# A change to a kernel

A Trainium2 kernel in raw Bass for eight cores. Each change is traced through the code before it is run; then its result is given, and at the end why.

## The inputs

From the reference program:

~~~python
kernel_name = 'mk_sandwich_d1_jaxref_1024_fbf93a'
def setup_inputs(seed: int = 0):
    np.random.seed(seed)
    _w = jnp.asarray
    def _L0_attn_setup():
        import jax, jax.numpy as jnp
        import numpy as np
        SHIFTS = (-32, -16, -4, -1, 1, 4, 16, 32)
        LN_EPS = 1e-05
        key = jax.random.key(seed)
        k_x, k_g, k_v, k_gm, k_bt = jax.random.split(key, 5)
        B, L, D = (4, 4096, 1024)
        n = len(SHIFTS) + 1
        scale = 1.0 / np.sqrt(D)
        x = jax.random.normal(k_x, (B, L, D), dtype=jnp.float32)
        gate_W = jax.random.normal(k_g, (n * D, D), dtype=jnp.float32) * scale
        value_W = jax.random.normal(k_v, (D, D), dtype=jnp.float32) * scale
        gamma = jnp.ones((D,), dtype=jnp.float32)
        beta = jnp.zeros((D,), dtype=jnp.float32)
        return {'x': x, 'gate_W': gate_W, 'value_W': value_W, 'gamma': gamma, 'beta': beta}
    _L0_attn_in = _L0_attn_setup()
    def _L0_ffn_setup():
        import jax, jax.numpy as jnp
        import numpy as np
        B, S, D_MODEL, D_HIDDEN = (4, 2048, 1024, 4096)
        def act_quant(x):
            scale = 127.0 / jnp.clip(jnp.max(jnp.abs(x), axis=-1, keepdims=True), 1e-05)
            return jnp.clip(jnp.round(x * scale), -128, 127) / scale
        def weight_quant(w):
            scale = 1.0 / jnp.clip(jnp.mean(jnp.abs(w)), 1e-05)
            return jnp.clip(jnp.round(w * scale), -1, 1) / scale
        def bit_linear(x, w):
            xq = x + jax.lax.stop_gradient(act_quant(x) - x)
            wq = w + jax.lax.stop_gradient(weight_quant(w) - w)
            return jnp.einsum('bsd,hd->bsh', xq, wq)
        def depthwise_conv1d(x_bcl, w, b):
            y = jax.lax.conv_general_dilated(x_bcl, w, window_strides=(1,), padding=[(1, 1)], dimension_numbers=('NCH', 'OIH', 'NCH'), feature_group_count=x_bcl.shape[1])
            return y + b[None, :, None]
        key = jax.random.key(seed)
        ks = jax.random.split(key, 5)
        lim1 = 1.0 / np.sqrt(D_MODEL)
        lim2 = 1.0 / np.sqrt(D_HIDDEN)
        limc = 1.0 / np.sqrt(3.0)
        return {'x': jax.random.normal(ks[0], (B, S, D_MODEL), dtype=jnp.float32), 'w1': jax.random.uniform(ks[1], (D_HIDDEN, D_MODEL), jnp.float32, -lim1, lim1), 'conv_w': jax.random.uniform(ks[2], (D_HIDDEN, 1, 3), jnp.float32, -limc, limc), 'conv_b': jax.random.uniform(ks[3], (D_HIDDEN,), jnp.float32, -limc, limc), 'w2': jax.random.uniform(ks[4], (D_MODEL, D_HIDDEN), jnp.float32, -lim2, lim2)}
    _L0_ffn_in = _L0_ffn_setup()
    _d = {
        "L0_attn_x": _L0_attn_in["x"],
        "L0_attn_gate_W": _L0_attn_in["gate_W"],
        "L0_attn_value_W": _L0_attn_in["value_W"],
        "L0_attn_gamma": _L0_attn_in["gamma"],
        "L0_attn_beta": _L0_attn_in["beta"],
        "L0_ffn_w1": _L0_ffn_in["w1"],
        "L0_ffn_conv_w": _L0_ffn_in["conv_w"],
        "L0_ffn_conv_b": _L0_ffn_in["conv_b"],
        "L0_ffn_w2": _L0_ffn_in["w2"],
    }
    _x0 = _d["L0_attn_x"]
    _d["L0_attn_x"] = jax.random.normal(jax.random.fold_in(jax.random.key(seed), 1), (4, 8192, 1024), dtype=_x0.dtype)
    del _x0
    return _d
~~~

## The kernel

This version passes the check below. Parts that the changes do not touch are left out, as marked.

~~~python
import contextlib
import numpy as np
import ml_dtypes
import concourse.bass as bass
import concourse.mybir as mybir
from concourse.bass_utils import run_bass_kernel_spmd
F32 = mybir.dt.float32
BF16 = mybir.dt.bfloat16
I16 = mybir.dt.int16
U16 = mybir.dt.uint16
F8 = mybir.dt.float8e4
ALU = mybir.AluOpType
AF = mybir.ActivationFunctionType
AX = mybir.AxisListType
B, SEQ, D = 4, 8192, 1024
DC = D // 128
H = 4096
HC = H // 128
NJ = 9
SHIFTS = [0, -32, -16, -4, -1, 1, 4, 16, 32]
LN_EPS = 1e-5
MAGIC = 1.5 * 2.0 ** 23
CT = 4096
NT = CT // 128
XR = CT + 128
HALO = NT
KR = CT + 16
V_ORDER = [HALO] + list(range(NT))
NV = len(V_ORDER)
NSTART = 10
GROUPS = [list(range(8)) + [HALO]] + [list(range(8 * g, 8 * g + 8)) for g in range(1, 4)]
V_POS = [list(range(NSTART))] + [[8 * g + 2 + i for i in range(8) if 8 * g + 2 + i < NV] for g in range(1, 4)]
NU = 10 * len(GROUPS)
STEPS = []
USTART = []
V_STEP = {}
G_STEP = {}
G_NUM = []
_q0 = 0
for _g, _tiles in enumerate(GROUPS):
    USTART.append(len(STEPS))
    for _k in V_POS[_g]:
# ... lines 43 to 46 left out
        for _i, _t in enumerate(_tiles):
# ... lines 48 to 50 left out
    _q0 += len(_tiles)
NS = len(STEPS)
USTART.append(NS)
NG = len(G_NUM)
NQ = NV
CHAIN_TILE = [t for tiles in GROUPS for t in tiles]
CHAIN_OF = {t: q for q, t in enumerate(CHAIN_TILE)}
ADDS = []
for _s in G_NUM:
    ADDS.append((ADDS[-1] if ADDS else 0) + (1 if STEPS[_s][2] else 0))
NACC = 17
SPACE = 7
LAST = [max(n for n in range(NG) if STEPS[G_NUM[n]][5] == q) for q in range(NQ)]
CSTART = [G_STEP[STEPS[G_NUM[n]][1], NJ - 1, 0] + 2 + SPACE * STEPS[G_NUM[n]][3] for n in LAST]
CHAIN_AT = {c: q for q, c in enumerate(CSTART)}
C_SQ_A, C_D1, C_D2, C_SQ_B, C_RES, C_OUT, C_SQ, C_MAX, C_X3, C_K3, C_KOUT = 2, 4, 6, 9, 12, 14, 15, 17, 21, 23, 25
LN_AT = {}
for _g in range(1, 4):
    for _i, _k in enumerate(V_POS[_g]):
        LN_AT[USTART[10 * (_g - 1)] + (12 if _g == 1 else 6) + 8 * _i] = _k
NW = 64
NWF = 4
ABS_AT = {92 + 3 * c // 2: c for c in range(NW)}
T_TOT = max(ABS_AT) + 4
QUANT_AT = {T_TOT + 7 + 7 * c // 4: c for c in range(NW)}
T_QEND = max(QUANT_AT)
F0 = NS
PER = [384] * 10 + [256]
NP = len(PER)
PT0 = [384 * p for p in range(NP)]
NTT = [n // 128 for n in PER]
LAG = 2
W1T = HC * NP
FT = HC * (NP + LAG)
TAIL = 12
def y_done(p, tt):
    return HC * (p + LAG) + (HC * tt + HC - 1) // NTT[p]
Y_TILES = [(p, tt) for p in range(NP) for tt in range(NTT[p])]
Y_AT = {y_done(p, tt): y for y, (p, tt) in enumerate(Y_TILES)}
def build_program():
    nc = bass.Bass("TRN2", target_bir_lowering=False)
    stack = contextlib.ExitStack()
    x_d = nc.dram_tensor("x_tm", [XR, D], F32, kind="ExternalInput").ap()
    gate_d = nc.dram_tensor("gate_prep", [NJ, 128, DC, D], F32, kind="ExternalInput").ap()
    value_d = nc.dram_tensor("value_prep", [128, DC, D], F32, kind="ExternalInput").ap()
    w1_d = nc.dram_tensor("w1_prep", [HC, 128, D], F32, kind="ExternalInput").ap()
    w2_d = nc.dram_tensor("w2_prep", [HC, 128, D], F32, kind="ExternalInput").ap()
    convw_d = nc.dram_tensor("conv_prep", [128, 3 * HC], F32, kind="ExternalInput").ap()
    convb_d = nc.dram_tensor("convb_prep", [128, HC], F32, kind="ExternalInput").ap()
    gamma_d = nc.dram_tensor("gamma_prep", [128, D], F32, kind="ExternalInput").ap()
    beta_d = nc.dram_tensor("beta_prep", [128, D], F32, kind="ExternalInput").ap()
    identf_d = nc.dram_tensor("identf", [128, 128], F32, kind="ExternalInput").ap()
    identb_d = nc.dram_tensor("identb", [128, 128], BF16, kind="ExternalInput").ap()
    onesf_d = nc.dram_tensor("onesf", [128, 128], F32, kind="ExternalInput").ap()
    mask_d = nc.dram_tensor("mask", [2, 1], F32, kind="ExternalInput").ap()
    out_d = nc.dram_tensor("out_tm", [CT, D], F32, kind="ExternalOutput").ap()
    v_d = nc.dram_tensor("v_dram", [XR, D], BF16, kind="Internal").ap()
    x1_d = nc.dram_tensor("x1_dram", [NT, 128, D], BF16, kind="Internal").ap()
    vw_d = nc.dram_tensor("vw_dram", [128, DC, D], BF16, kind="Internal").ap()
    gw_d = nc.dram_tensor("gw_dram", [NJ, 128, DC, D], BF16, kind="Internal").ap()
    x2_d = nc.dram_tensor("x2_dram", [CT, D], F32, kind="Internal").ap()
    k3_d = nc.dram_tensor("k3_dram", [KR, D], BF16, kind="Internal").ap()
    m1_d = nc.dram_tensor("m1_dram", [128, HC, D // 2], BF16, kind="Internal").ap()
    m2_d = nc.dram_tensor("m2_dram", [128, HC, D // 2], BF16, kind="Internal").ap()
    top = [17408]
    def alloc(name, shape, dtype, at=None):
        off = top[0] if at is None else at
        t = nc.alloc_sbuf_tensor_at(name, shape, dtype, offset=off)
        end = off + ((int(np.prod(shape[1:])) * mybir.dt.size(dtype) + 31) & ~31)
        if at is None:
            top[0] = end
        return t, off
    identf, _ = alloc("identf_s", [128, 128], F32)
    identb, _ = alloc("identb_s", [128, 128], BF16)
    onesf, _ = alloc("onesf_s", [128, 128], F32)
    convw, _ = alloc("convw_s", [128, 3 * HC], F32)
    cw, _ = alloc("cw_s", [128, 3 * HC], F32)
    convb, _ = alloc("convb_s", [128, HC], F32)
    mask, _ = alloc("mask_s", [2, 1], F32)
    exps, _ = alloc("exps_s", [128, 12], F32)
    nhalf, half, mone, magic = (exps[:, 3 * i:3 * i + 3] for i in range(4))
    st6, _ = alloc("st6", [128, 4, 12], F32)
    mv_v, _ = alloc("mv_v", [128, NV, 2], F32)
    mv_y, _ = alloc("mv_y", [128, NT, 2], F32)
# ... lines 135 to 138 left out
    hmx, _ = alloc("hmx", [128, NP, 3], F32)
    hM, _ = alloc("hM", [128, NP, 3], F32)
    hR, _ = alloc("hR", [128, NP, 3], F32)
    hS, _ = alloc("hS", [128, NP, 3], F32)
    c2, _ = alloc("c2", [128, NP, 3], F32)
    wpart, _ = alloc("wpart", [128, NW], F32)
    wsum, _ = alloc("wsum", [128, 2], F32)
    wtot, _ = alloc("wtot", [128, 2], F32)
    wmean, _ = alloc("wmean", [128, 2], F32)
    ws, _ = alloc("ws", [128, 2], F32)
    wq2, _ = alloc("wq2", [128, 1], F32)
    gamma, _ = alloc("gamma_s", [128, D], F32)
    beta, _ = alloc("beta_s", [128, D], F32)
    wf, wf_off = alloc("wf", [128, NWF, D], F32)
    gate_t, gate_off = alloc("gate_t", [128, 2, DC, D], BF16)
    x1T, x1_off = alloc("x1T", [128, 9, DC, 128], BF16)
    wq8, _ = alloc("wq8", [128, 4, D], F8)
    xv, xv_off = alloc("xv", [128, D], F32)
    x1b, _ = alloc("x1b", [128, D], BF16)
    hx, _ = alloc("hx", [128, DC, 2], BF16)
    acc, acc_off = alloc("acc", [128, NACC, D], F32)
    top[0] += 2304
    vr, vr_off = alloc("vr", [128, 6, D], BF16)
    gr, _ = alloc("gr", [128, 3, D], BF16)
    pr, _ = alloc("pr", [128, 3, D], BF16)
    xt, _ = alloc("xt", [128, 2, D], F32)
    sq, _ = alloc("sq", [128, D], F32)
    kb, _ = alloc("kb", [128, 2, D], BF16)
    mfin, _ = alloc("mfin", [128, 384], BF16)
    diag, _ = alloc("diag", [128, 3, 128], F32)
    junk, _ = alloc("junk", [128, D], BF16)
    assert top[0] <= 229376, top[0]
    m1_t, _ = alloc("m1_t", [128, HC, D], F8, at=wf_off)
    m2_t, _ = alloc("m2_t", [128, HC, D], F8, at=gate_off + 16384)
# ... lines 173 to 177 left out
    yt, _ = alloc("yt", [128, 2, D], F32, at=acc_off + 14 * 4096)
    cv, _ = alloc("cv", [128, 4, 384], F32, at=xv_off)
    abt, _ = alloc("abt", [128, 4, 384], U16, at=x1_off + 8 * 2048)
    mt, _ = alloc("mt", [128, 4, 384], BF16, at=x1_off + 8 * 2048 + 3072)
    ps = nc.alloc_psum_tensor("ps", [128, 8, 512], F32)
    def semaphore(n):
        return stack.enter_context(nc.semaphore(n))
    def semaphores(n, k):
        return [semaphore(f"{n}{i}") for i in range(k)]
    s_const, s_kpad, s_m2l, s_xv, s_x1s, s_gmb = (semaphore(n) for n in ("const", "kpad", "m2l", "xv", "x1s", "gmb"))
    s_val, s_xld, s_x1t, s_vst = semaphores("val", 4), semaphores("xld", 6), semaphores("x1t", 9), semaphores("vst", 3)
    s_vld, s_gld, s_gst, s_gsw = semaphores("vld", 6), semaphores("gld", 2), semaphores("gst", 2), semaphores("gsw", 2)
    s_wld, s_wst, s_xt = semaphores("wld", NWF), semaphores("wst", 4), semaphores("xt", 2)
    s_x2st, s_kst, s_m1l, s_k3w = semaphores("x2st", NACC), semaphores("kst", 2), semaphores("m1l", 2), semaphores("k3w", 2)
    s_out = semaphores("outst", 2)
    s_mm, s_wtp, s_w1, s_mtr, s_sbc, s_wmm = (semaphore(n) for n in ("mm", "wtp", "w1", "mtr", "sbc", "wmm"))
    s_ev, s_sqa, s_sqb, s_sqr, s_x3, s_rnd, s_wab, s_wtc, s_wrnd, s_tap, s_silu, s_yev = (
        semaphore(n) for n in ("ev", "sqa", "sqb", "sqr", "x3", "rnd", "wab", "wtc", "wrnd", "tap", "silu", "yev"))
    s_x1b, s_mvv, s_hx, s_bn, s_prod, s_add, s_d1, s_d2, s_p3, s_mx, s_k3 = (
        semaphore(n) for n in ("x1b", "mvv", "hx", "bn", "prod", "add", "d1", "d2", "p3", "mx", "k3"))
    s_wsum, s_wcl, s_wq8, s_st1, s_st2, s_and, s_max, s_fold, s_hmx, s_diag, s_qi, s_qc, s_mvy, s_yad = (
        semaphore(n) for n in ("wsum", "wcl", "wq8", "st1", "st2", "and", "max", "fold", "hmx", "diag", "qi", "qc", "mvy", "yad"))
    s_ini, s_pl, s_rv, s_na, s_nb, s_nc, s_ra, s_rb, s_ab, s_wsc, s_hS, s_yab = (
        semaphore(n) for n in ("ini", "pl", "rv", "na", "nb", "nc", "ra", "rb", "ab", "wsc", "hS", "yab"))
    def v_rows(t):
        return [(16, 0, 48), (CT + 32, 48, 128)] if t == HALO else [(64 + 128 * t, 0, 128)]
    def tile_p(t):
        return 2 if t == HALO else 128
    def token_rows(ap, t, shift):
        if t == HALO:
            return ap[63 + shift:64 + CT + shift + 1:CT + 1, :]
        return ap[64 + 128 * t + shift:192 + 128 * t + shift, :]
    def x1_slot(k):
        return 8 if k == 0 else (k - 1) % 9
    def x1t_done(k):
        return 16 * len([r for r in range(k + 1) if x1_slot(r) == x1_slot(k)])
    def gate_stationary(t, kc):
        return hx[:, kc, :] if t == HALO else x1T[:, t % 9, kc, :]
    def w_chunk(c):
        return w1_d[c] if c < HC else w2_d[c - HC]
    def m_chunk(c):
        return m1_d[:, c, :] if c < HC else m2_d[:, c - HC, :]
    def wld_done(c, second):
        return 16 * (c // NWF + 1 + (NW // NWF if second else 0))
    def vst_done(k):
        n = [0, 0, 0]
        for r in range(k + 1):
            n[V_STEP[r] % 3] += 32 if r == 0 else 16
        return list(enumerate(n))
    def v_needed(t, j):
        if t == HALO:
            return 1 if SHIFTS[j] > 0 else 0
        if SHIFTS[j] == 0:
            return t + 1
        return t + 1 if SHIFTS[j] < 0 or t == NT - 1 else t + 2
    def x2st_done(q):
        return 16 * len([r for r in range(q + 1) if r % NACC == q % NACC and CHAIN_TILE[r] != HALO])
    with nc.Block() as block:
        @block.sync
        def _(E):
            for k in range(NSTART):
                E.wait_ge(s_x1b, k + 1)
                if k == 9:
                    E.wait_ge(s_mm, 1)
                    E.wait_ge(s_hx, 1)
                E.dma_start_transpose(out=x1T[:, x1_slot(k)], in_=pr[:, k % 3, :]).then_inc(s_x1t[x1_slot(k)], 16)
            for o, i in ((identf[:], identf_d), (identb[:], identb_d), (onesf[:], onesf_d), (convw[:], convw_d),
                         (convb[:], convb_d), (mask[:], mask_d)):
                E.dma_start(out=o, in_=i).then_inc(s_const, 16)
            stored = [-1]
            def load_v(s):
                if s < NS and STEPS[s][0] == "g":
                    _, _, j, _, t, _, n = STEPS[s]
                    if n >= 6:
                        E.wait_ge(s_prod, n - 5)
                    k = v_needed(t, j)
                    if k > stored[0]:
                        for slot, value in vst_done(k):
                            E.wait_ge(s_vst[slot], value)
                        stored[0] = k
                    E.dma_start(out=vr[0:tile_p(t), n % 6, :], in_=token_rows(v_d, t, SHIFTS[j])).then_inc(s_vld[n % 6], 16)
            for tick in range(5, F0 + FT + TAIL):
                load_v(tick + 5)
                for u in range(10, NU):
                    if tick == USTART[u - 1] + 1:
                        E.wait_ge(s_mm, USTART[u - 1])
                        if u < 12:
                            E.wait_ge(s_gst[u % 2], 16 * 5)
                        E.wait_ge(s_gst[(u % 10) % 2], 16 * ((u % 10) // 2 + 1))
                        E.dma_start(out=gate_t[:, u % 2], in_=vw_d if u % 10 == 0 else gw_d[u % 10 - 1]).then_inc(s_gld[u % 2], 16)
                k = LN_AT.get(tick + 5)
                if k is not None:
                    if k > NSTART:
                        E.wait_ge(s_x1b, k)
                    E.dma_start(out=xv[:], in_=token_rows(x_d, V_ORDER[k], 0)).then_inc(s_xv, 16)
                for g in range(1, 4):
                    for i, k in enumerate(V_POS[g]):
                        if tick == G_STEP[g - 1, NJ - 1, i] + 2:
                            E.wait_ge(s_mm, G_STEP[g - 1, NJ - 1, i] + 1)
                            E.wait_ge(s_x1s, 16 * (k - NSTART + 1))
                            E.dma_start_transpose(out=x1T[:, x1_slot(k)], in_=x1_d[V_ORDER[k]]).then_inc(s_x1t[x1_slot(k)], 16)
                if tick == 30:
                    E.dma_start(out=gamma[:], in_=gamma_d).then_inc(s_gmb, 16)
                    E.dma_start(out=beta[:], in_=beta_d).then_inc(s_gmb, 16)
                q = CHAIN_AT.get(tick)
                if q is not None:
                    t = CHAIN_TILE[q]
                    if q >= 2:
                        E.wait_ge(s_p3, q - 1)
                    E.dma_start(out=xt[0:tile_p(t), q % 2, :], in_=token_rows(x_d, t, 0)).then_inc(s_xt[q % 2], 16)
                c = ABS_AT.get(tick + 5)
                if c is not None:
# ... lines 290 to 299 left out
                for k in range(2):
                    if tick == (T_QEND + 9, USTART[NU - 1] + 1)[k]:
                        for s in range(4):
                            E.wait_ge(s_wst[s], 16 * (NW // 4))
                        if k:
                            E.wait_ge(s_mm, USTART[NU - 1])
                        E.dma_start(out=m1_t[:, 16 * k:16 * k + 16, :].bitcast(BF16), in_=m1_d[:, 16 * k:16 * k + 16, :]).then_inc(s_m1l[k], 16)
                if tick == NS + 1:
                    E.wait_ge(s_mm, NS)
                    E.dma_start(out=m2_t[:].bitcast(BF16), in_=m2_d).then_inc(s_m2l, 16)
                for p in range(NP):
                    if tick == (F0 - 12 if p == 0 else F0 + HC * (p - 1) + 2):
# ... lines 312 to 314 left out
                        E.wait_ge(s_kst[1], 16 * ((q + 1) // 2))
                        E.wait_ge(s_kpad, 16)
                        if p == 0:
                            for r in (23, 24):
                                E.wait_ge(s_x2st[r % NACC], x2st_done(r))
                            E.wait_ge(s_k3, 25)
                        elif p == 1:
# ... lines 322 to 327 left out
                if y is not None:
# ... lines 329 to 333 left out
                    if y == 0:
                        for r in range(NQ):
                            if CHAIN_TILE[r] != HALO and r + NACC >= NQ:
                                E.wait_ge(s_x2st[r % NACC], x2st_done(r))
                    E.dma_start(out=xt[:, e % 2, :], in_=x2_d[128 * y:128 * y + 128, :]).then_inc(s_xt[e % 2], 16)
            for s in range(2):
                E.wait_ge(s_out[s], 16 * (NT // 2))
        @block.gpsimd
        def _(E):
            made = [0]
            def step(instr):
                instr.then_inc(s_pl, 1)
                made[0] += 1
                E.wait_ge(s_pl, made[0])
            def deviation(k):
                E.wait_ge(s_mvv, k + 1)
                step(E.tensor_scalar(cols["t0"][:, k:k + 1], mv_v[:, k, 1:2], LN_EPS, None, ALU.add))
                E.tensor_tensor(cols["rv"][:, k:k + 1], cols["t0"][:, k:k + 1], nhalf[:, 0:1], ALU.pow).then_inc(s_rv, 1)
            for k in range(4):
                E.dma_start(out=gate_t[:, 0, 2 * k:2 * k + 2, :], in_=value_d[:, 2 * k:2 * k + 2, :]).then_inc(s_val[k], 16)
            E.memset(nhalf, -0.5)
            E.memset(half, 0.5)
            E.memset(mone, -1.0)
            E.memset(magic, MAGIC).then_inc(s_ini, 1)
            E.wait_ge(s_ini, 1)
            E.dma_start(out=gate_t[:, 1], in_=gate_d[0]).then_inc(s_gsw[1], 16)
            for k in range(NSTART):
                deviation(k)
            for tick in range(5, F0 + FT + TAIL):
                for u in range(2, 10):
                    if tick == max(USTART[u - 1] + 1, 5):
                        E.wait_ge(s_mm, USTART[u - 1])
                        E.wait_ge(s_gst[u % 2], 16 * (u // 2))
                        E.dma_start(out=gate_t[:, u % 2], in_=gate_d[u - 1]).then_inc(s_gsw[u % 2], 16)
                if tick == 20:
                    E.wait_ge(s_const, 16 * 6)
                k = LN_AT.get(tick - 1)
                if k is not None:
                    deviation(k)
                q = CHAIN_AT.get(tick)
                if q is not None:
                    P = tile_p(CHAIN_TILE[q])
# ... lines 376 to 378 left out
                if q is not None:
                    P = tile_p(CHAIN_TILE[q])
# ... lines 381 to 384 left out
                if q is not None:
                    P = tile_p(CHAIN_TILE[q])
# ... lines 387 to 389 left out
                if q is not None:
                    P = tile_p(CHAIN_TILE[q])
# ... lines 392 to 396 left out
                if q is not None:
                    P = tile_p(CHAIN_TILE[q])
# ... lines 399 to 401 left out
                if q is not None:
                    P = tile_p(CHAIN_TILE[q])
# ... lines 404 to 407 left out
                if q is not None:
                    P = tile_p(CHAIN_TILE[q])
# ... lines 410 to 447 left out
        def _(E):
            sets = [0]
            freed = {}
            def stats(src, P):
                s = sets[0]
                if s - 4 in freed:
                    E.wait_ge(*freed[s - 4])
                E.bn_stats(st6[0:P, s % 4, 0:6], src(0))
                E.bn_stats(st6[0:P, s % 4, 6:12], src(1)).then_inc(s_bn, 1)
                sets[0] += 1
                return s
            def aggr(s, out, P, sem, count):
                E.wait_ge(s_bn, s + 1)
                E.bn_aggr(out, st6[0:P, s % 4, :]).then_inc(sem, 1)
                freed[s] = (sem, count)
            def make_x1b(k, out, x):
                E.wait_ge(s_rv, k + 1)
                E.tensor_scalar(out, x, mv_v[:, k, 0:1], cols["rv"][:, k:k + 1], ALU.subtract, ALU.mult).then_inc(s_x1b, 1)
            def start_x1b(k):
                if k >= 3:
                    E.wait_ge(s_x1t[x1_slot(k - 3)], x1t_done(k - 3))
                make_x1b(k, pr[:, k % 3, :], acc[:, k % 6, :])
            for k in range(NSTART):
                E.wait_ge(s_xld[k % 6], 16 * (k // 6 + 1) + (16 if k % 6 == 0 else 0))
                s = stats(lambda h: acc[:, k % 6, 512 * h:512 * h + 512], 128)
                if k:
                    start_x1b(k - 1)
                aggr(s, mv_v[:, k, :], 128, s_mvv, k + 1)
                if k == 6:
                    E.wait_ge(s_x1t[8], 16)
                    E.tensor_copy(hx[:], x1T[:, 8, :, 47:81:33]).then_inc(s_hx, 1)
            start_x1b(NSTART - 1)
            E.wait_ge(s_x1b, NSTART)
            y_held = {}
            v_held = {}
            for tick in range(F0 + FT + TAIL):
                f = tick - F0
                if tick < NS and STEPS[tick][0] == "g":
                    _, _, j, _, t, q, n = STEPS[tick]
                    P = tile_p(t)
                    E.wait_ge(s_ev, tick + 1)
                    E.wait_ge(s_vld[n % 6], 16 * (n // 6 + 1))
                    if j == 0:
                        if q >= NACC:
                            E.wait_ge(s_x2st[q % NACC], x2st_done(q - NACC))
                            E.wait_ge(s_k3, q - NACC + 1)
                        E.tensor_tensor(acc[0:P, q % NACC, :], gr[0:P, tick % 3, :], vr[0:P, n % 6, :], ALU.mult).then_inc(s_prod, 1)
                    else:
                        if n >= 3:
                            E.wait_ge(s_add, ADDS[n - 3])
                        if j == 1 and t == 0:
                            for k in range(NSTART - 3, NSTART):
                                E.wait_ge(s_x1t[x1_slot(k)], x1t_done(k))
                        E.tensor_tensor(pr[0:P, n % 3, :], gr[0:P, tick % 3, :], vr[0:P, n % 6, :], ALU.mult).then_inc(s_prod, 1)
                if 0 <= f < W1T:
                    hc, n = f % HC, PER[f // HC]
                    E.wait_ge(s_tap, f + 1)
                    E.scalar_tensor_tensor(cv[:, f % 4, 0:n], ps[:, 4 + f % 3, 1:n + 1], cw[:, 3 * hc + 1:3 * hc + 2], cv[:, f % 4, 0:n],
                                           ALU.mult, ALU.add).then_inc(s_st1, 1)
                if 1 <= tick <= NS and STEPS[tick - 1][0] == "g" and STEPS[tick - 1][2]:
                    _, _, _, _, t, q, m = STEPS[tick - 1]
                    P = tile_p(t)
                    E.wait_ge(s_prod, m + 1)
                    if ADDS[m] > 1:
                        E.wait_ge(s_add, ADDS[m] - 1)
# ... lines 513 to 515 left out
                    else:
                        E.tensor_tensor(acc[0:P, q % NACC, :], acc[0:P, q % NACC, :], pr[0:P, m % 3, :], ALU.add).then_inc(s_add, 1)
                if 1 <= f <= W1T:
                    i = f - 1
# ... lines 520 to 536 left out
                if q is not None:
                    P = tile_p(CHAIN_TILE[q])
# ... lines 539 to 544 left out
                if q is not None:
                    P = tile_p(CHAIN_TILE[q])
# ... lines 547 to 551 left out
                if q is not None:
                    P = tile_p(CHAIN_TILE[q])
# ... lines 554 to 558 left out
                if q is not None:
                    P = tile_p(CHAIN_TILE[q])
# ... lines 561 to 563 left out
                if q is not None:
                    P = tile_p(CHAIN_TILE[q])
                    E.wait_ge(s_rnd, q + 1)
                    if q >= 2:
                        E.wait_ge(s_kst[q % 2], 16 * (q // 2))
                        if q == 2:
                            E.wait_ge(s_kpad, 16)
                    E.tensor_scalar(kb[0:P, q % 2, :], acc[0:P, q % NACC, :], MAGIC, cols["scm"][0:P, q:q + 1], ALU.subtract, ALU.mult).then_inc(s_k3, 1)
                if tick == T_TOT - 1:
                    E.wait_ge(s_wab, NW)
# ... lines 574 to 586 left out
                if f >= 7 and r % 4 == 0 and p < NP:
# ... lines 588 to 590 left out
                    if b == 0:
                        if p == 0:
                            E.wait_ge(s_wq8, NW)
                            for s in range(4):
                                E.wait_ge(s_wst[s], 16 * (NW // 4))
                            E.wait_ge(s_mm, NS)
                        else:
                            E.wait_ge(s_fold, 2 * p)
                        E.tensor_scalar(mt[:, :, 0:n].bitcast(U16), piece, 0x7fff, None, ALU.bitwise_and).then_inc(s_and, 1)
# ... lines 600 to 633 left out
                if f >= 44 and p < NP and r < 17:
# ... lines 635 to 640 left out
                    elif r < 16:
# ... lines 642 to 645 left out
                        piece = hs[p % 3][:, 4 * b:4 * b + 4, 0:n]
                        E.tensor_tensor(piece.bitcast(I16), piece, ps[:, 7:8, 0:n].broadcast_to([128, 4, n]), ALU.mult).then_inc(s_qi, 1)
                y = Y_AT.get(f - 2)
                if y is not None:
# ... lines 650 to 661 left out
        def _(E):
            junked = []
            def store_v(s):
                k = STEPS[s][1]
                E.wait_ge(s_ev, s + 1)
                for r, lo, hi in v_rows(V_ORDER[k]):
                    E.dma_start(out=v_d[r:r + hi - lo, :], in_=gr[lo:hi, s % 3, :]).then_inc(s_vst[s % 3], 16)
            def load_x(k):
                if k < NSTART:
                    s = k % 6
                    if k >= 6:
                        E.wait_ge(s_x1b, k - 5)
                    for r, lo, hi in v_rows(V_ORDER[k]):
                        E.dma_start(out=acc[lo:hi, s, :], in_=x_d[r:r + hi - lo, :]).then_inc(s_xld[s], 16)
            for k in range(NSTART):
                load_x(k)
            E.wait_ge(s_ini, 1)
            for tick in range(F0 + FT + TAIL):
                f = tick - F0
                if tick == T_TOT:
                    E.wait_ge(s_wtp, 1)
                    u = 2 * (tick % 4)
                    E.copy(wtot[:], ps[:, u, 0:2]).then_inc(s_wtc, 1)
                if tick < NS:
                    s = tick
                    u = 2 * (s % 4)
                    E.wait_ge(s_mm, s + 1)
                    if s >= 3:
                        if STEPS[s - 3][0] == "v":
                            E.wait_ge(s_vst[s % 3], vst_done(STEPS[s - 3][1])[s % 3][1])
                        else:
                            E.wait_ge(s_prod, STEPS[s - 3][6] + 1)
                    if STEPS[s][0] == "v":
                        E.activation(gr[:, s % 3, :], ps[:, u:u + 2, :], AF.Copy).then_inc(s_ev, 1)
                    else:
                        P = tile_p(STEPS[s][4])
                        E.activation(gr[0:P, s % 3, :], ps[0:P, u:u + 2, :], AF.Sigmoid).then_inc(s_ev, 1)
                if 1 <= tick <= NS and STEPS[tick - 1][0] == "v":
                    store_v(tick - 1)
                for u in range(10):
                    if tick == USTART[u] + 3:
                        if u:
                            E.wait_ge(s_gsw[u % 2], 16 * ((u + 1) // 2))
                        else:
                            for k in range(4):
                                E.wait_ge(s_val[k], 16)
                        E.dma_start(out=gw_d[u - 1] if u else vw_d, in_=gate_t[:, u % 2]).then_inc(s_gst[u % 2], 16)
                k = LN_AT.get(tick - 5)
                if k is not None:
                    E.wait_ge(s_x1b, k + 1)
                    E.dma_start(out=x1_d[V_ORDER[k]], in_=x1b[:]).then_inc(s_x1s, 16)
                if 0 <= f < W1T:
                    hc, n = f % HC, PER[f // HC]
# ... lines 715 to 751 left out
                if q is not None:
                    P = tile_p(CHAIN_TILE[q])
# ... lines 754 to 760 left out
                if q is not None:
                    P = tile_p(CHAIN_TILE[q])
# ... lines 763 to 774 left out
                if q is not None:
                    P = tile_p(CHAIN_TILE[q])
# ... lines 777 to 782 left out
                if q is not None:
                    P = tile_p(CHAIN_TILE[q])
# ... lines 785 to 792 left out
                if q is not None:
# ... lines 794 to 799 left out
                    if q == 0:
                        E.dma_start(out=k3_d[CT + 2:KR, :], in_=kb[0:KR - CT - 2, 0, :]).then_inc(s_kpad, 16)
                y = Y_AT.get(f - 6)
                if y is not None:
# ... lines 804 to 816 left out
        @block.tensor
        def _(E):
            for s in range(NS):
                u = 2 * (s % 4)
                if s >= 4:
                    E.wait_ge(s_ev, s - 3)
                unit = max(v for v in range(NU) if USTART[v] <= s)
                if s == USTART[unit]:
                    if unit >= 10:
                        E.wait_ge(s_gld[unit % 2], 16 * ((unit - 10) // 2 + 1))
                    elif unit:
                        E.wait_ge(s_gsw[unit % 2], 16 * ((unit + 1) // 2))
                if s == T_TOT:
                    E.wait_ge(s_const, 16 * 6)
                    E.wait_ge(s_wsum, 1)
                    E.matmul(ps[:, u, 0:2], onesf[:], wsum[:], start=True, stop=True).then_inc(s_wtp, 1)
                    E.wait_ge(s_wtc, 1)
                if STEPS[s][0] == "v":
                    k = STEPS[s][1]
                    E.wait_ge(s_x1t[x1_slot(k)], x1t_done(k))
                    for kc in range(DC):
                        if s == 0 and kc % 2 == 0:
                            E.wait_ge(s_val[kc // 2], 16)
                        for h in range(2):
                            mm = E.matmul(ps[:, u + h, :], x1T[:, x1_slot(k), kc, :], gate_t[:, unit % 2, kc, 512 * h:512 * h + 512],
                                          start=(kc == 0), stop=(kc == DC - 1))
                    mm.then_inc(s_mm, 1)
                else:
                    t = STEPS[s][4]
                    P = tile_p(t)
                    if s == G_STEP[0, 0, 8]:
                        E.wait_ge(s_hx, 1)
                    for kc in range(DC):
                        for h in range(2):
                            mm = E.matmul(ps[0:P, u + h, :], gate_stationary(t, kc), gate_t[:, unit % 2, kc, 512 * h:512 * h + 512],
                                          start=(kc == 0), stop=(kc == DC - 1))
                    mm.then_inc(s_mm, 1)
            E.wait_ge(s_ev, NS - 2)
            for f in range(FT):
                if f < W1T:
                    p, hc = divmod(f, HC)
# ... lines 858 to 864 left out
                    for kc in range(DC):
                        mm = E.matmul(ps[:, 4 + f % 3, 0:w], m1_t[:, hc, 128 * kc:128 * kc + 128], k3w[p % 2][:, kc, 0:w],
                                      start=(kc == 0), stop=(kc == DC - 1))
                    mm.then_inc(s_w1, 1)
                p, r = divmod(f - 39, HC)
                if f >= 39 and r == 0 and p < NP:
                    E.wait_ge(s_fold, 2 * p + 2)
                    if p:
                        E.wait_ge(s_qi, 8 * p)
                    else:
                        E.wait_ge(s_ev, NS)
                    for tt in range(NTT[p]):
                        mm = E.transpose(ps[:, 7, 64 * tt:64 * tt + 64].bitcast(BF16), mfin[:, 128 * tt:128 * tt + 128], identb[:])
                    mm.then_inc(s_mtr, 1)
                p, r = divmod(f - 43, HC)
                if f >= 43 and r == 0 and p < NP:
                    E.wait_ge(s_diag, p + 1)
                    for tt in range(NTT[p]):
                        mm = E.matmul(ps[:, 7, 128 * tt:128 * tt + 128], onesf[:], diag[:, tt, :], start=True, stop=True)
                    mm.then_inc(s_sbc, 1)
                p, hc = divmod(f, HC)
                p -= LAG
                if p >= 0:
                    for s in range(hc * NTT[p], (hc + 1) * NTT[p]):
                        tt, kc = divmod(s, HC)
                        y = sum(NTT[:p]) + tt
                        u = 2 * (y % 2)
                        if kc == 0:
                            if y == 0:
                                E.wait_ge(s_ev, NS)
                                E.wait_ge(s_m2l, 16)
                            if y >= 2:
                                E.wait_ge(s_yev, y - 1)
                        if tt == 0 and kc % 4 == 0:
                            E.wait_ge(s_qc, 8 * p + kc // 4 + 1)
                        for h in range(2):
                            mm = E.matmul(ps[:, u + h, :], hs[p % 3][:, kc, 128 * tt:128 * tt + 128], m2_t[:, kc, 512 * h:512 * h + 512],
                                          start=(kc == 0), stop=(kc == HC - 1))
                        if kc == HC - 1:
                            mm.then_inc(s_wmm, 1)
    stack.close()
    return nc
# ... lines 907 to 917 left out
        identf=np.eye(128, dtype=np.float32),
        identb=np.eye(128).astype(ml_dtypes.bfloat16),
        onesf=np.ones((128, 128), dtype=np.float32))
    in_maps = []
    for core in range(8):
# ... lines 923 to 941 left out
    for core in range(len(core_ids)):
# ... lines 943 to 946 left out
~~~

## The check

Each version is built for the chip and then run in the instruction-level simulator with its race detector on. The run must end, and the outputs must be finite and agree with the reference within bounds. A version can fail by a data race, a semaphore race, a deadlock, NaN or inf, wrong values, a read of memory that it has not written, or a refusal by the build. The simulator fills memory that was never written with NaN and refuses most reads of bytes that still belong to an earlier tile. The race detector takes semaphore waits and drains, with what follows from them, as order. Queue order serves between TensorE's matmuls and transposes, except in the row-tile case below; on another engine it does not order a compute instruction's write after an earlier compute instruction's read, whatever the distance. It also counts as data races, when nothing orders them, two engines on one PSUM bank and 32-partition quadrant, reads included; two matmuls from different row tiles of one tiling mode into one bank and quadrant; and two Pool instructions in which different Q7 cores both read or both write the same 16 partitions, the cores being counted from each operand's start partition. A wait on an engine's compute instruction covers its earlier compute instructions. Most reads of SBUF or PSUM bytes last written under another tensor's name are refused, padding included.

## Change 1, to the kernel above

~~~diff
--- before.py
+++ after.py
@@ -51,6 +51,37 @@
     _q0 += len(_tiles)
 NS = len(STEPS)
 USTART.append(NS)
+TP_BEFORE = {0: [0, 1, 2]}
+for _k in range(3, NSTART):
+    TP_BEFORE[_k - 2] = [_k]
+for _g in range(1, 4):
+    for _i, _k in enumerate(V_POS[_g]):
+        _s = G_STEP[_g - 1, NJ - 1, _i + 2] if _i < 6 else USTART[10 * _g] + _i - 6
+        TP_BEFORE.setdefault(_s, []).append(_k)
+P_NUM = {}
+T_NUM = {}
+GR_NUM = {}
+VR_NUM = {}
+VR_USER = []
+_p = 0
+for _s in range(NS):
+    for _k in TP_BEFORE.get(_s, ()):
+        T_NUM[_k] = _p
+        _p += 1
+        if _k >= NSTART:
+            VR_NUM["t", _k] = len(VR_USER)
+            VR_USER.append(("t", _k))
+    P_NUM[_s] = _p
+    GR_NUM[_s] = _s
+    _p += 1
+    if STEPS[_s][0] == "g":
+        VR_NUM["g", _s] = len(VR_USER)
+        VR_USER.append(("g", _s))
+NPS = _p
+def steps_done(s):
+    return P_NUM[s - 1] + 1
+def tiles_done(k):
+    return T_NUM[k] + 1
 NG = len(G_NUM)
 NQ = NV
 CHAIN_TILE = [t for tiles in GROUPS for t in tiles]
@@ -184,8 +215,8 @@
         return stack.enter_context(nc.semaphore(n))
     def semaphores(n, k):
         return [semaphore(f"{n}{i}") for i in range(k)]
-    s_const, s_kpad, s_m2l, s_xv, s_x1s, s_gmb = (semaphore(n) for n in ("const", "kpad", "m2l", "xv", "x1s", "gmb"))
-    s_val, s_xld, s_x1t, s_vst = semaphores("val", 4), semaphores("xld", 6), semaphores("x1t", 9), semaphores("vst", 3)
+    s_const, s_idb, s_kpad, s_m2l, s_xv, s_x1s, s_gmb = (semaphore(n) for n in ("const", "idb", "kpad", "m2l", "xv", "x1s", "gmb"))
+    s_val, s_xld, s_vst = semaphores("val", 4), semaphores("xld", 6), semaphores("vst", 3)
     s_vld, s_gld, s_gst, s_gsw = semaphores("vld", 6), semaphores("gld", 2), semaphores("gst", 2), semaphores("gsw", 2)
     s_wld, s_wst, s_xt = semaphores("wld", NWF), semaphores("wst", 4), semaphores("xt", 2)
     s_x2st, s_kst, s_m1l, s_k3w = semaphores("x2st", NACC), semaphores("kst", 2), semaphores("m1l", 2), semaphores("k3w", 2)
@@ -209,8 +240,9 @@
         return ap[64 + 128 * t + shift:192 + 128 * t + shift, :]
     def x1_slot(k):
         return 8 if k == 0 else (k - 1) % 9
-    def x1t_done(k):
-        return 16 * len([r for r in range(k + 1) if x1_slot(r) == x1_slot(k)])
+    def vr_free(m):
+        kind, at = VR_USER[m]
+        return (s_mm, tiles_done(at)) if kind == "t" else (s_prod, STEPS[at][6] + 1)
     def gate_stationary(t, kc):
         return hx[:, kc, :] if t == HALO else x1T[:, t % 9, kc, :]
     def w_chunk(c):
@@ -235,32 +267,34 @@
     with nc.Block() as block:
         @block.sync
         def _(E):
-            for k in range(NSTART):
-                E.wait_ge(s_x1b, k + 1)
-                if k == 9:
-                    E.wait_ge(s_mm, 1)
-                    E.wait_ge(s_hx, 1)
-                E.dma_start_transpose(out=x1T[:, x1_slot(k)], in_=pr[:, k % 3, :]).then_inc(s_x1t[x1_slot(k)], 16)
-            for o, i in ((identf[:], identf_d), (identb[:], identb_d), (onesf[:], onesf_d), (convw[:], convw_d),
+            E.dma_start(out=identb[:], in_=identb_d).then_inc(s_idb, 16)
+            for o, i in ((identf[:], identf_d), (onesf[:], onesf_d), (convw[:], convw_d),
                          (convb[:], convb_d), (mask[:], mask_d)):
                 E.dma_start(out=o, in_=i).then_inc(s_const, 16)
             stored = [-1]
             def load_v(s):
+                for k in TP_BEFORE.get(s, ()):
+                    if k >= NSTART:
+                        m = VR_NUM["t", k]
+                        E.wait_ge(*vr_free(m - 6))
+                        E.wait_ge(s_x1s, 16 * (k - NSTART + 1))
+                        E.dma_start(out=vr[:, m % 6, :], in_=x1_d[V_ORDER[k]]).then_inc(s_vld[m % 6], 16)
                 if s < NS and STEPS[s][0] == "g":
-                    _, _, j, _, t, _, n = STEPS[s]
-                    if n >= 6:
-                        E.wait_ge(s_prod, n - 5)
+                    _, _, j, _, t, _, _ = STEPS[s]
+                    m = VR_NUM["g", s]
+                    if m >= 6:
+                        E.wait_ge(*vr_free(m - 6))
                     k = v_needed(t, j)
                     if k > stored[0]:
                         for slot, value in vst_done(k):
                             E.wait_ge(s_vst[slot], value)
                         stored[0] = k
-                    E.dma_start(out=vr[0:tile_p(t), n % 6, :], in_=token_rows(v_d, t, SHIFTS[j])).then_inc(s_vld[n % 6], 16)
+                    E.dma_start(out=vr[0:tile_p(t), m % 6, :], in_=token_rows(v_d, t, SHIFTS[j])).then_inc(s_vld[m % 6], 16)
             for tick in range(5, F0 + FT + TAIL):
                 load_v(tick + 5)
                 for u in range(10, NU):
                     if tick == USTART[u - 1] + 1:
-                        E.wait_ge(s_mm, USTART[u - 1])
+                        E.wait_ge(s_mm, steps_done(USTART[u - 1]))
                         if u < 12:
                             E.wait_ge(s_gst[u % 2], 16 * 5)
                         E.wait_ge(s_gst[(u % 10) % 2], 16 * ((u % 10) // 2 + 1))
@@ -270,12 +304,6 @@
                     if k > NSTART:
                         E.wait_ge(s_x1b, k)
                     E.dma_start(out=xv[:], in_=token_rows(x_d, V_ORDER[k], 0)).then_inc(s_xv, 16)
-                for g in range(1, 4):
-                    for i, k in enumerate(V_POS[g]):
-                        if tick == G_STEP[g - 1, NJ - 1, i] + 2:
-                            E.wait_ge(s_mm, G_STEP[g - 1, NJ - 1, i] + 1)
-                            E.wait_ge(s_x1s, 16 * (k - NSTART + 1))
-                            E.dma_start_transpose(out=x1T[:, x1_slot(k)], in_=x1_d[V_ORDER[k]]).then_inc(s_x1t[x1_slot(k)], 16)
                 if tick == 30:
                     E.dma_start(out=gamma[:], in_=gamma_d).then_inc(s_gmb, 16)
                     E.dma_start(out=beta[:], in_=beta_d).then_inc(s_gmb, 16)
@@ -302,10 +330,10 @@
                         for s in range(4):
                             E.wait_ge(s_wst[s], 16 * (NW // 4))
                         if k:
-                            E.wait_ge(s_mm, USTART[NU - 1])
+                            E.wait_ge(s_mm, steps_done(USTART[NU - 1]))
                         E.dma_start(out=m1_t[:, 16 * k:16 * k + 16, :].bitcast(BF16), in_=m1_d[:, 16 * k:16 * k + 16, :]).then_inc(s_m1l[k], 16)
                 if tick == NS + 1:
-                    E.wait_ge(s_mm, NS)
+                    E.wait_ge(s_mm, steps_done(NS))
                     E.dma_start(out=m2_t[:].bitcast(BF16), in_=m2_d).then_inc(s_m2l, 16)
                 for p in range(NP):
                     if tick == (F0 - 12 if p == 0 else F0 + HC * (p - 1) + 2):
@@ -356,17 +384,18 @@
             E.memset(mone, -1.0)
             E.memset(magic, MAGIC).then_inc(s_ini, 1)
             E.wait_ge(s_ini, 1)
-            E.dma_start(out=gate_t[:, 1], in_=gate_d[0]).then_inc(s_gsw[1], 16)
             for k in range(NSTART):
                 deviation(k)
+                if k == 4:
+                    E.dma_start(out=gate_t[:, 1], in_=gate_d[0]).then_inc(s_gsw[1], 16)
             for tick in range(5, F0 + FT + TAIL):
                 for u in range(2, 10):
                     if tick == max(USTART[u - 1] + 1, 5):
-                        E.wait_ge(s_mm, USTART[u - 1])
+                        E.wait_ge(s_mm, steps_done(USTART[u - 1]))
                         E.wait_ge(s_gst[u % 2], 16 * (u // 2))
                         E.dma_start(out=gate_t[:, u % 2], in_=gate_d[u - 1]).then_inc(s_gsw[u % 2], 16)
                 if tick == 20:
-                    E.wait_ge(s_const, 16 * 6)
+                    E.wait_ge(s_const, 16 * 5)
                 k = LN_AT.get(tick - 1)
                 if k is not None:
                     deviation(k)
@@ -465,7 +494,7 @@
                 E.tensor_scalar(out, x, mv_v[:, k, 0:1], cols["rv"][:, k:k + 1], ALU.subtract, ALU.mult).then_inc(s_x1b, 1)
             def start_x1b(k):
                 if k >= 3:
-                    E.wait_ge(s_x1t[x1_slot(k - 3)], x1t_done(k - 3))
+                    E.wait_ge(s_mm, tiles_done(k - 3))
                 make_x1b(k, pr[:, k % 3, :], acc[:, k % 6, :])
             for k in range(NSTART):
                 E.wait_ge(s_xld[k % 6], 16 * (k // 6 + 1) + (16 if k % 6 == 0 else 0))
@@ -473,8 +502,8 @@
                 if k:
                     start_x1b(k - 1)
                 aggr(s, mv_v[:, k, :], 128, s_mvv, k + 1)
-                if k == 6:
-                    E.wait_ge(s_x1t[8], 16)
+                if k == 4:
+                    E.wait_ge(s_ev, tiles_done(0))
                     E.tensor_copy(hx[:], x1T[:, 8, :, 47:81:33]).then_inc(s_hx, 1)
             start_x1b(NSTART - 1)
             E.wait_ge(s_x1b, NSTART)
@@ -485,20 +514,20 @@
                 if tick < NS and STEPS[tick][0] == "g":
                     _, _, j, _, t, q, n = STEPS[tick]
                     P = tile_p(t)
-                    E.wait_ge(s_ev, tick + 1)
-                    E.wait_ge(s_vld[n % 6], 16 * (n // 6 + 1))
+                    m = VR_NUM["g", tick]
+                    E.wait_ge(s_ev, steps_done(tick + 1))
+                    E.wait_ge(s_vld[m % 6], 16 * (m // 6 + 1))
                     if j == 0:
                         if q >= NACC:
                             E.wait_ge(s_x2st[q % NACC], x2st_done(q - NACC))
                             E.wait_ge(s_k3, q - NACC + 1)
-                        E.tensor_tensor(acc[0:P, q % NACC, :], gr[0:P, tick % 3, :], vr[0:P, n % 6, :], ALU.mult).then_inc(s_prod, 1)
+                        E.tensor_tensor(acc[0:P, q % NACC, :], gr[0:P, GR_NUM[tick] % 3, :], vr[0:P, m % 6, :], ALU.mult).then_inc(s_prod, 1)
                     else:
                         if n >= 3:
                             E.wait_ge(s_add, ADDS[n - 3])
                         if j == 1 and t == 0:
-                            for k in range(NSTART - 3, NSTART):
-                                E.wait_ge(s_x1t[x1_slot(k)], x1t_done(k))
-                        E.tensor_tensor(pr[0:P, n % 3, :], gr[0:P, tick % 3, :], vr[0:P, n % 6, :], ALU.mult).then_inc(s_prod, 1)
+                            E.wait_ge(s_mm, tiles_done(NSTART - 1))
+                        E.tensor_tensor(pr[0:P, n % 3, :], gr[0:P, GR_NUM[tick] % 3, :], vr[0:P, m % 6, :], ALU.mult).then_inc(s_prod, 1)
                 if 0 <= f < W1T:
                     hc, n = f % HC, PER[f // HC]
                     E.wait_ge(s_tap, f + 1)
@@ -593,7 +622,7 @@
                             E.wait_ge(s_wq8, NW)
                             for s in range(4):
                                 E.wait_ge(s_wst[s], 16 * (NW // 4))
-                            E.wait_ge(s_mm, NS)
+                            E.wait_ge(s_mm, steps_done(NS))
                         else:
                             E.wait_ge(s_fold, 2 * p)
                         E.tensor_scalar(mt[:, :, 0:n].bitcast(U16), piece, 0x7fff, None, ALU.bitwise_and).then_inc(s_and, 1)
@@ -663,7 +692,7 @@
             junked = []
             def store_v(s):
                 k = STEPS[s][1]
-                E.wait_ge(s_ev, s + 1)
+                E.wait_ge(s_ev, steps_done(s + 1))
                 for r, lo, hi in v_rows(V_ORDER[k]):
                     E.dma_start(out=v_d[r:r + hi - lo, :], in_=gr[lo:hi, s % 3, :]).then_inc(s_vst[s % 3], 16)
             def load_x(k):
@@ -673,19 +702,27 @@
                         E.wait_ge(s_x1b, k - 5)
                     for r, lo, hi in v_rows(V_ORDER[k]):
                         E.dma_start(out=acc[lo:hi, s, :], in_=x_d[r:r + hi - lo, :]).then_inc(s_xld[s], 16)
-            for k in range(NSTART):
+            for k in range(4):
                 load_x(k)
             E.wait_ge(s_ini, 1)
+            E.activation(junk[:, 0:1], exps[:, 0:1], AF.Sigmoid)
             for tick in range(F0 + FT + TAIL):
                 f = tick - F0
                 if tick == T_TOT:
                     E.wait_ge(s_wtp, 1)
-                    u = 2 * (tick % 4)
+                    u = 2 * (P_NUM[tick] % 4)
                     E.copy(wtot[:], ps[:, u, 0:2]).then_inc(s_wtc, 1)
+                for k in TP_BEFORE.get(tick, ()):
+                    E.wait_ge(s_mm, tiles_done(k))
+                    if k == 9:
+                        E.wait_ge(s_hx, 1)
+                    E.activation(x1T[:, x1_slot(k)], ps[:, 2 * (T_NUM[k] % 4), :].bitcast(BF16).rearrange("p (c t) -> p c t", t=128),
+                                 AF.Copy).then_inc(s_ev, 1)
+                    load_x(k + 4)
                 if tick < NS:
                     s = tick
-                    u = 2 * (s % 4)
-                    E.wait_ge(s_mm, s + 1)
+                    u = 2 * (P_NUM[s] % 4)
+                    E.wait_ge(s_mm, steps_done(s + 1))
                     if s >= 3:
                         if STEPS[s - 3][0] == "v":
                             E.wait_ge(s_vst[s % 3], vst_done(STEPS[s - 3][1])[s % 3][1])
@@ -817,9 +854,26 @@
         @block.tensor
         def _(E):
             for s in range(NS):
-                u = 2 * (s % 4)
-                if s >= 4:
-                    E.wait_ge(s_ev, s - 3)
+                for k in TP_BEFORE.get(s, ()):
+                    p = T_NUM[k]
+                    if k == 0:
+                        E.wait_ge(s_idb, 16)
+                    if p >= 4:
+                        E.wait_ge(s_ev, p - 3)
+                    if k < NSTART:
+                        E.wait_ge(s_x1b, k + 1)
+                        row = pr[:, k % 3, :]
+                    else:
+                        m = VR_NUM["t", k]
+                        E.wait_ge(s_vld[m % 6], 16 * (m // 6 + 1))
+                        row = vr[:, m % 6, :]
+                    tp = ps[:, 2 * (p % 4), :].bitcast(BF16)
+                    for kc in range(DC):
+                        mm = E.transpose(tp[:, 128 * kc:128 * kc + 128], row[:, 128 * kc:128 * kc + 128], identb[:])
+                    mm.then_inc(s_mm, 1)
+                u = 2 * (P_NUM[s] % 4)
+                if P_NUM[s] >= 4:
+                    E.wait_ge(s_ev, P_NUM[s] - 3)
                 unit = max(v for v in range(NU) if USTART[v] <= s)
                 if s == USTART[unit]:
                     if unit >= 10:
@@ -827,13 +881,13 @@
                     elif unit:
                         E.wait_ge(s_gsw[unit % 2], 16 * ((unit + 1) // 2))
                 if s == T_TOT:
-                    E.wait_ge(s_const, 16 * 6)
+                    E.wait_ge(s_const, 16 * 5)
                     E.wait_ge(s_wsum, 1)
                     E.matmul(ps[:, u, 0:2], onesf[:], wsum[:], start=True, stop=True).then_inc(s_wtp, 1)
                     E.wait_ge(s_wtc, 1)
                 if STEPS[s][0] == "v":
                     k = STEPS[s][1]
-                    E.wait_ge(s_x1t[x1_slot(k)], x1t_done(k))
+                    E.wait_ge(s_ev, tiles_done(k))
                     for kc in range(DC):
                         if s == 0 and kc % 2 == 0:
                             E.wait_ge(s_val[kc // 2], 16)
@@ -851,7 +905,7 @@
                             mm = E.matmul(ps[0:P, u + h, :], gate_stationary(t, kc), gate_t[:, unit % 2, kc, 512 * h:512 * h + 512],
                                           start=(kc == 0), stop=(kc == DC - 1))
                     mm.then_inc(s_mm, 1)
-            E.wait_ge(s_ev, NS - 2)
+            E.wait_ge(s_ev, NPS - 2)
             for f in range(FT):
                 if f < W1T:
                     p, hc = divmod(f, HC)
@@ -872,7 +926,7 @@
                     if p:
                         E.wait_ge(s_qi, 8 * p)
                     else:
-                        E.wait_ge(s_ev, NS)
+                        E.wait_ge(s_ev, NPS)
                     for tt in range(NTT[p]):
                         mm = E.transpose(ps[:, 7, 64 * tt:64 * tt + 64].bitcast(BF16), mfin[:, 128 * tt:128 * tt + 128], identb[:])
                     mm.then_inc(s_mtr, 1)
@@ -891,7 +945,7 @@
                         u = 2 * (y % 2)
                         if kc == 0:
                             if y == 0:
-                                E.wait_ge(s_ev, NS)
+                                E.wait_ge(s_ev, NPS)
                                 E.wait_ge(s_m2l, 16)
                             if y >= 2:
                                 E.wait_ge(s_yev, y - 1)
~~~

### Trace

1. The diff, hunk by hunk.
 - Tables: `TP_BEFORE`, `P_NUM`, `T_NUM`, `GR_NUM`, `VR_NUM`, `NPS`, `steps_done` and `tiles_done` are new.
 - Semaphores: `s_x1t` goes and `s_idb` comes; `x1t_done` becomes `vr_free`.
 - Sync: both sets of DMA transposes into `x1T` go. `identb` loads first. `load_v` also loads `x1_d` rows into `vr`, and `s_mm` targets become `steps_done(...)`.
 - Pool: the gate 0 load moves after `deviation(4)`; `s_const` drops to 5 loads.
 - Vector: `pr` reuse waits on `s_mm`, the `hx` copy moves to k=4 behind `s_ev`, and `vr` slots go by m.
 - Scalar: four loads first, a dummy Sigmoid into `junk`, PSUM copies into `x1T`, and bank pairs by `P_NUM`.
 - Tensor: transposes into bank `2 * (p % 4)`, steps into pair `2 * (P_NUM[s] % 4)`, and end waits `NPS - 2` and `NPS`.

2. Numbering. Value steps total 10+8+8+7 = 33 and gate steps 9*33 = 297, so NS = 330. USTART[10], [20] and [30] are 91, 171 and 251. Transposes: 3 before step 0, one before each of steps 1 to 7, then 8, 8 and 7, which is 33. So NPS = 363. First trips: T_NUM[0..2] = 0,1,2, P_NUM[0] = 3, T_NUM[3] = 4, P_NUM[1] = 5, up to T_NUM[9] = 16, P_NUM[7] = 17. `steps_done(s)` is P_NUM[s-1]+1, the number of `s_mm` or `s_ev` increments once step s-1 is done. Scalar takes the transposes of a tick ahead of its step, as Tensor does, so both counters follow p.

3. Does the start deadlock? Transpose 0 needs x1b 1, which Vector makes at k=1 from the first loads. `load_x(4)` follows copy 0. Vector at k=4 waits for `s_xld[4]`, then `start_x1b(3)` waits for `s_mm` 1, already met. `load_x(7)` follows copy 3 at tick 1; that transpose needs x1b 4, made at k=4. `load_x(9)` follows copy 5, which needs x1b 6, made at k=6. No cycle appears. Copy 9 waits for `s_hx`, set at k=4.

4. `hx` and slot 8. The copy reads `x1T[:, 8]` after `E.wait_ge(s_ev, tiles_done(0))`, that is `s_ev` 1, so the halo tile is written. k=9 overwrites slot 8 only after `s_mm` 17, which covers step 0's read, and after `s_hx`. Closed.

5. Later `x1T` slots. k=10 goes to slot 0, before step 84; the last reader of tile 0 is step 82, and Scalar waits for the transpose's `s_mm`, which follows it in Tensor order. k=17 goes to slot 7 before step 92, with last reader 89; value step 98 waits for `s_ev` of `tiles_done(17)`. Group 2: k=18 evicts tile 8, last read at 163, before step 165. Group 3: k=26 comes before 245, its tile last read at 243. All are behind their readers.

6. `vr` slots. Users are numbered in `VR_USER` in load order; slot m%6 is reloaded after `vr_free(m - 6)`, either the transpose's `s_mm` or the product's `s_prod`. Readers wait for `16 * (m // 6 + 1)`. x1 rows are waited through `s_x1s`. Counts and order agree.

7. `pr` in the start phase. Slot k%3 is rewritten after `s_mm` `tiles_done(k-3)`, and the first gate use at j=1, t=0 waits for `tiles_done(NSTART - 1)`. That replaces all three removed waits.

8. Is the transpose legal? The output is a bf16 view of one 2 KiB bank: eight runs of 128 elements, 256 bytes each, aligned and of even length. The Trainium skill's PSUM page says a 2-byte transpose fills whole 4-byte words in that form and never accumulates. Scalar reads it as bf16 in any element position, which that page permits. Input and identity are both bf16. Inside the step loop, p waits for `s_ev` p-3, so the evacuation of p-4, the previous holder of the same pair, is complete.

9. T_TOT = 92 + 94 + 4 = 190 has no transpose before it (those steps are 84 to 92, 165 to 172 and 245 to 251). Tensor and Scalar both take pair `2 * (P_NUM[190] % 4)`. Closed.

10. The dummy Sigmoid reads `exps` column 0, written by Pool before `s_ini`, and Scalar waits for `s_ini`. Its one `junk` column is not read in the printed lines. `identb` is waited by `s_idb`; the remaining five constants give `16 * 5`.

11. Hand-over to the second phase. The wait there is `E.wait_ge(s_ev, NPS - 2)`, and the first matmul after it writes `ps[:, 4 + f % 3, 0:w]`: bank 4 at f=0, bank 5 at f=1, bank 6 at f=2. Which banks are still unread when the wait passes? Before the change the last steps were 328 (328%4 = 0, banks 0,1) and 329 (329%4 = 1, banks 2,3). Leaving two outstanding left only banks 0 to 3, so 4 to 7 were free.

12. With the change, the wait is for 361, so positions 0 to 360 are evacuated. Position 361 has 361%4 = 1, banks 2,3. Position 362, the last step 329, has 362%4 = 2, so u = 4: banks 4,5. Its Sigmoid on Scalar reads `ps[0:P, u:u + 2, :]`, that is banks 4 and 5, and it is position 362 that the wait leaves open. The 33 transposes moved the phase of the rotation by one, since 33%4 = 1.

13. Does anything else order Scalar's read of position 362 before the f=0 write? The `NPS` waits stand at f=39 (`r == 0`, before the transpose into bank 7) and at y == 0, which occurs at p >= LAG, f = 64. Both are later. The lines before the f=0 matmul are partly left out. The loads feeding it are seen: the k3 load of p=0 is issued at tick F0-12, behind `s_k3` 25 and `x2st_done` of 23 and 24. The `m1_t` loads wait for `s_wst`, the second also for `steps_done(USTART[NU - 1])`. None follows step 329's Sigmoid. Vector's product of step 329 feeds chains later than 24, so no path comes through it either.

14. What happens: Tensor finishes step 329, whose increment lets Scalar begin its Sigmoid over banks 4,5. Tensor needs only evacuation 361 before it starts f=0 into bank 4 with start=True. Scalar's read of bank 4 and Tensor's write to it have no order, on all four quadrants (the last tile has 128 partitions). f=1 does the same to bank 5. It is a write after an unordered read as well as two engines on one bank and quadrant. The Trainium skill's PSUM page states that such a pairing is a collision with wrong data.

15. Remaining places: banks 6,7 (position 359, 359%4 = 3) are covered by 361. Banks 2,3 of position 361 are covered by the wait for `NPS` at y == 0. Only banks 4 and 5 are exposed.

16. Weighing: the start phase, slots and counters close. The fault is the lagging wait `NPS - 2`, with bank 4 as the first place. The detector works from order, so the missing edge should count on every schedule unless an unseen line waits on the last `s_ev`. The forecast is a data race on PSUM bank 4 between step 329's Sigmoid and the first w1 matmul.

Verdict before the run: it fails with a data race (chance of passing: 5 in 100).

### Result

The version failed with a data race.

~~~text
PsumBankConflict: PSUM bank conflict (core 0): Activation READ(ps) and the earlier PE WRITE(ps) both use PSUM bank 4, partitions 0-31, and nothing orders them: the earlier instruction is PE instruction #5552 and engine Activation is only synchronized with PE instructions through #5545.
Prior Instruction I-19013 :  PE Matmult out=[dt.float32@ps_set+2048:[[4096, 128], [1, 386]]] in=[dt.bfloat16@k3w0_116_set+2400:[[3200, 128], [1, 386]], dt.float8e4@m1_t_111_set+768:[[32768, 128], [1, 128]]] start_tensor_calc=False stop_tensor_calc=False tile_size=(128, 128) tile_position=(0, 0) 
Current Instruction I-10895 : ACT Activation out=[dt.bfloat16@gr_103_set+2048:[[3072, 128], [1, 1024]]] in=[dt.float32@ps_set+2048:[[4096, 128], [1, 1024]], 0, 1, 0] func=ActivationFunctionType.Sigmoid  update:S[ev]++1
~~~

## Trying a fix

Steps 12 to 14 found this. `ps_set+2048` is bank 4; the 386-column Matmult #5552 is the f=0 write, and the 1024-column Sigmoid reads position 362. Rotation now ends in banks 4,5, so the wait must count `NPS`, not `NPS - 2`.

~~~diff
--- before.py
+++ after.py
@@ -906,5 +906,5 @@
                                           start=(kc == 0), stop=(kc == DC - 1))
                     mm.then_inc(s_mm, 1)
-            E.wait_ge(s_ev, NPS - 2)
+            E.wait_ge(s_ev, NPS)
             for f in range(FT):
                 if f < W1T:
~~~

All 363 evacuations, the last Sigmoid included, now precede f=0, which covers banks 4 and 5; the later `NPS` waits already hold. Scalar reaches that Sigmoid without needing any second-phase matmul, so no cycle should arise, and the count is reachable. The remaining risk is a fault that the early stop hid, in left-out second-phase lines that may rest on the old transpose or step counts. Chance of passing: 89 in 100.

The patched version passed the check.

The run confirms that waiting for all 363 evacuations before f=0 removes the race, and that it hid no later fault which the check looks for; the patched version was not run on a chip. The patch cures the fault at one line, and the whole change stays. It gives up the overlap of the last Sigmoid with the first w1 matmuls, and makes the later `E.wait_ge(s_ev, NPS)` lines at f=39 and y == 0 redundant. The forecast's risk about left-out lines was a guess, which did not come true.

## Why change 1 failed

A wait that leaves the newest evacuations open is safe only while the next phase touches none of their banks in the 32-partition quadrants that they read, before other waits or drains, with what follows from them, cover them. The count and the bank rotation, `u = 2 * (P_NUM[s] % 4)`, therefore have to be checked together.

Before the change, steps 328 and 329 fell on banks 0 to 3, clear of the first w1 matmuls.

The PSUM page of the Trainium skill says that TensorE writing while ScalarE reads one bank and quadrant is an unarbitrated hardware error with wrong data, so a chip is exposed as well; not run.

The trace in hindsight. The forecast was right, and by the true cause. Step 12 decided it, set against the f=0 write to bank 4 in step 11; both hold. These numbers of the trace were recounted: NS 330, NPS 363, P_NUM[7] 17, T_TOT 190 and 33%4 = 1.

Step 9's list is loose: it omits the start transposes before steps 0 to 7, and its range 84 to 92 takes in step 90, which has none. Step 190 is clear of them all.

Steps 13 and 16 rested partly on left-out lines before the f=0 matmul. The message settles that doubt, since it finds no order there, and the patched version passed with that one wait raised.

To carry over. When a change adds users to a rotating PSUM bank sequence, or takes some away, recompute which banks the last uses occupy and set them against any later phase whose wait deliberately leaves the last evacuations open.
